# A change to a kernel

A Trainium2 kernel in Tile for eight cores. Each change is traced through the code before it is run; then its result is given, and at the end why.

## The inputs

From the reference program:

~~~python
kernel_name = 'mk_xattn_ffn_d1_seqx_r4_282c24'
~~~

The reference program's inputs, by name, type and shape, before any split over the cores:

~~~text
x: bfloat16 [32, 256, 256]
ctx_1024: bfloat16 [32, 120, 256]
L0_xattn_Wq: bfloat16 [256, 256]
L0_xattn_Wk: bfloat16 [256, 256]
L0_xattn_Wv: bfloat16 [256, 256]
L0_xattn_Wp: bfloat16 [256, 256]
L0_xattn_bp: bfloat16 [256]
L0_ffn_norm_weight: bfloat16 [256]
L0_ffn_router_weight: bfloat16 [16, 256]
L0_ffn_router_bias: bfloat16 [16]
L0_ffn_fc1_weight: bfloat16 [16, 1024, 256]
L0_ffn_fc1_bias: bfloat16 [16, 1024]
L0_ffn_fc2_weight: bfloat16 [16, 256, 1024]
L0_ffn_fc2_bias: bfloat16 [16, 256]
~~~

## The kernel

This version passes the check below. Parts that the changes do not touch are left out, as marked.

~~~python
# ... lines 1 to 4 stand in the diff
BF = mybir.dt.bfloat16
F32 = mybir.dt.float32
F16 = mybir.dt.float16
I32 = mybir.dt.int32
U32 = mybir.dt.uint32
CORES = ("core_a", "core_b", "hbm")
GROUP = [list(range(8))]
# ... lines 12 to 19 stand in the diff
        "ctx_1024": (CORES, None, None),
        "L0_ffn_fc1_weight": (CORES, None, None),
        "L0_ffn_fc1_bias": (CORES, None),
        "L0_ffn_fc2_weight": (CORES, None, None),
        "L0_ffn_fc2_bias": (CORES, None),
    }
def kernel(tc, ins, outs):
    nc = tc.nc
    V, S, G, T = nc.vector, nc.scalar, nc.gpsimd, nc.tensor
# ... lines 29 to 59 stand in the diff
        nc.sync.dma_start(out=rb[:], in_=ins["L0_ffn_router_bias"].rearrange("(o d) -> o d", o=1))
        wn = sb.tile([128, 4, 2048], BF, name="wn", tag="wnsel")
        w1n = [wn[:, e].rearrange("p (c d) -> p c d", c=8) for e in range(2)]
        w2n = [wn[:, 2 + e].rearrange("p (c f) -> p c f", c=2) for e in range(2)]
        b1 = sb.tile([128, 2, 8], BF, name="b1")
        b1f = sb.tile([128, 2, 8], F32, name="b1f")
        b2 = sb.tile([1, 2, 256], BF, name="b2")
        for e in range(2):
            nc.sync.dma_start(out=w1n[e], in_=ins["L0_ffn_fc1_weight"][e].rearrange("(p c) d -> p c d", c=8))
# ... lines 69 to 86 stand in the diff
        V.tensor_scalar(out=pm[:, 0:1], in0=pidx[:], scalar1=16, scalar2=None, op0=ALU.bitwise_and)
        V.tensor_scalar(out=pm[:, 1:2], in0=pidx[:], scalar1=0x38, scalar2=7, op0=ALU.bitwise_and, op1=ALU.logical_shift_left)
        V.tensor_scalar(out=pm[:, 2:3], in0=pidx[:], scalar1=7, scalar2=None, op0=ALU.bitwise_and)
        pmf = sb.tile([128, 4], F32, name="pmf")
        V.tensor_copy(pmf[:, 0:3], pm[:, 0:3])
        meo = sb.tile([128, 2], F32, name="meo")
        V.tensor_scalar(out=meo[:, 0:1], in0=pmf[:, 0:1], scalar1=-1.0 / 16, scalar2=1.0, op0=ALU.mult, op1=ALU.add)
        V.tensor_scalar(out=meo[:, 1:2], in0=pmf[:, 0:1], scalar1=1.0 / 16, scalar2=None, op0=ALU.mult)
        ctxT = sb.tile([128, 2, 4, 120], BF, name="ctxT")
        for c in range(2):
            tp = m_ps([128, 4, 120], BF, "ctp")
            for b in range(4):
                T.transpose(tp[:, b, :], ctx[:, b, c * 128:(c + 1) * 128], ident[0:120, 0:120])
            S.copy(ctxT[:, c], tp[:])
        kT = sb.tile([128, 2, 2, 480], BF, name="kT")
        for oc in range(2):
            kp = m_ps([128, 480], F32, "kp")
            for kc in range(2):
                T.matmul(kp[:], lhsT=wk_[:, kc, oc * 128:(oc + 1) * 128], rhs=ctxT[:, kc].rearrange("p b s -> p (b s)"), start=(kc == 0), stop=(kc == 1))
            V.tensor_scalar(out=kT[:, oc, 0], in0=kp[:], scalar1=meo[:, 0:1], scalar2=None, op0=ALU.mult)
            S.activation(out=kT[:, oc, 1], in_=kp[:], func=AF.Copy, scale=meo[:, 1:2])
        wqc = sb.tile([128, 2, 256], BF, name="wqc")
        cm = m_ps([128, 256], F32, "cm")
        for kc in range(2):
            T.matmul(cm[:], lhsT=onesb[:], rhs=wq[:, kc], start=(kc == 0), stop=(kc == 1))
        for kc in range(2):
            V.scalar_tensor_tensor(out=wqc[:, kc], in0=cm[:], scalar=-1.0 / 256, in1=wq[:, kc], op0=ALU.mult, op1=ALU.add)
# ... lines 114 to 126 left out
        G.memset(vz[:, :, :, 16:17], 1.0)
        pb = [None] * 4
        def stage_q(b):
# ... lines 130 to 137 left out
            tp = m_ps([128, 2, 256], BF, "xtp")
# ... lines 139 to 154 left out
        def stage_v(b):
            vp = m_ps([120, 256], F32, "vp")
            for kc in range(2):
                T.matmul(vp[:], lhsT=ctxT[:, kc, b, :], rhs=wv[:, kc], start=(kc == 0), stop=(kc == 1))
            V.tensor_copy(vz[:, b, :, 0:16], vp[:].rearrange("p (h d) -> p h d", d=16))
        smT = sb.tile([128, 2, 18], F32, name="smT")
        wr = sb.tile([128, 2, 16], F32, name="wr")
        wrb = sb.tile([128, 2, 2, 16], BF, name="wrb")
        Rv = sb.tile([128, 16], F32, name="Rv")
# ... lines 164 to 168 left out
        def stage_router():
            tp = m_ps([128, 2, 18], BF, "smtp")
# ... lines 171 to 183 left out
            V.tensor_tensor(out=sq[:], in0=wc[:], in1=wc[:], op=ALU.mult)
            rp = m_ps([128, 16], F32, "wnorm")
            for c in range(2):
                T.matmul(rp[:], lhsT=onesf[:], rhs=sq[:, c], start=(c == 0), stop=(c == 1))
            rs = sb.tile([128, 16], F32, name="rs")
            V.tensor_scalar(out=rs[:], in0=rp[:], scalar1=16.2 * 16.2, scalar2=1e-12, op0=ALU.mult, op1=ALU.add)
            G.tensor_tensor(out=Rv[:], in0=rs[:], in1=half[:], op=ALU.pow)
            wp_ps = m_ps([128, 2, 256], BF, "wptp")
            for dc in range(2):
                for kc in range(2):
                    T.transpose(wp_ps[:, dc, kc * 128:(kc + 1) * 128], wpx[:, kc, dc * 128:(dc + 1) * 128], ident[:])
            V.tensor_copy(wpT[:], wp_ps[:])
            pw = m_ps([128, 2, 16], F32, "pw")
            for kc in range(2):
                n = 0
                for dc in range(2):
                    for a in range(2):
                        T.matmul(pw[:, kc, :], lhsT=wpT[:, dc, kc * 128:(kc + 1) * 128], rhs=wrb[:, dc, a, :], start=(n == 0), stop=(n == 3))
# ... lines 202 to 204 left out
            split(wpx[:, :, 256:272], wpx[:, :, 272:288], pws[:])
            bpT = sb.tile([128, 2], BF, name="bpT")
            V.tensor_copy(bpT[:], smT[:, :, 17])
            bw = m_ps([1, 16], F32, "bw")
            n = 0
            for dc in range(2):
                for a in range(2):
                    T.matmul(bw[:], lhsT=bpT[:, dc:dc + 1], rhs=wrb[:, dc, a, :], start=(n == 0), stop=(n == 3))
# ... lines 213 to 216 left out
            rbp = m_ps([128, 16], F32, "rbp")
            T.matmul(rbp[:], lhsT=onesb[0:1, :], rhs=rb[:], start=True, stop=True)
            V.tensor_copy(rbb[:], rbp[:])
        rsum = sb.tile([128, 8, 16], F32, name="rsum")
        OT = sb.tile([128, 8, 2, 128], BF, name="OT", tag="otres")
        x1 = sb.tile([128, 8, 256], F32, name="x1")
        st2 = sb.tile([128, 8, 6], F32, name="st2")
        mv2 = sb.tile([128, 8, 2], F32, name="mv2")
        u2 = sb.tile([128, 8], F32, name="u2")
# ... lines 226 to 231 stand in the diff
            for oc in range(2):
                for hf in range(2):
                    sp = s_ps("sp")
                    for par in range(2):
                        for ii in range(2):
                            r0 = 32 * (2 * hf + ii)
                            T.matmul(sp[0:120, ii, par * 256:(par + 1) * 256], lhsT=kT[r0:r0 + 32, oc, par, b * 120:(b + 1) * 120], rhs=qT[r0:r0 + 32, oc, b * 256:(b + 1) * 256], start=True, stop=True)
                    h0 = oc * 8 + hf * 4
                    S.activation(out=P[:, h0:h0 + 4, :], in_=sp[0:120].rearrange("p a (c q) -> p (a c) q", c=2), func=AF.Exp, scale=SCALE)
            pb[b] = P
        def stage_o(b):
            P = pb[b]
            for h2 in range(2):
                t = 2 * b + h2
                op = m_ps([128, 16, 17], F32, "op")
                for h in range(16):
                    T.matmul(op[:, h, :], lhsT=P[:, h, h2 * 128:(h2 + 1) * 128], rhs=vz[:, b, h, :], start=True, stop=True)
                On = wk.tile([128, 16, 16], BF, name="On")
                V.reciprocal(rsum[:, t, :], op[:, :, 16])
                V.tensor_tensor(out=On[:], in0=op[:, :, 0:16], in1=rsum[:, t, :].unsqueeze(2).to_broadcast([128, 16, 16]), op=ALU.mult)
                ot = m_ps([128, 2, 128], BF, "otp")
                for c in range(2):
                    T.transpose(ot[:, c, :], On[:, c * 8:(c + 1) * 8, :].rearrange("p h d -> p (h d)"), ident[:])
                V.tensor_copy(OT[:, t], ot[:])
        def stage_x1(t):
            xp = m_ps([128, 288], F32, "xp")
            T.matmul(xp[:], lhsT=onesb[0:1, :], rhs=bpx[:], start=True, stop=False)
            for c in range(2):
                T.matmul(xp[:], lhsT=xT[:, c, t * 128:(t + 1) * 128], rhs=ix[:, c], start=False, stop=False)
            for c in range(2):
                T.matmul(xp[:], lhsT=OT[:, t, c, :], rhs=wpx[:, c], start=False, stop=(c == 1))
            S.copy(x1[:, t, :], xp[:, 0:256])
            V.bn_stats(out=st2[:, t, :], in_=xp[:, 0:256])
            V.bn_aggr(out=mv2[:, t, :], in_=st2[:, t, :])
            V.tensor_reduce(out=rl[:, t, :], in_=xp[:, 256:288].rearrange("p (a e) -> p e a", a=2), axis=AX.X, op=ALU.add)
            G.tensor_scalar(out=u2[:, t:t + 1], in0=mv2[:, t, 1:2], scalar1=1.0 + EPS, scalar2=EPS * EPS, op0=ALU.mult, op1=ALU.add)
            G.tensor_tensor(out=s2[:, t:t + 1], in0=u2[:, t:t + 1], in1=mhalf[:, t:t + 1], op=ALU.pow)
            V.tensor_scalar(out=lg[:, t, :], in0=rl[:, t, :], scalar1=s2[:, t:t + 1], scalar2=None, op0=ALU.mult)
            V.tensor_scalar(out=rows[:, t, 0:256], in0=x1[:, t, :], scalar1=mv2[:, t, 0:1], scalar2=s2[:, t:t + 1], op0=ALU.subtract, op1=ALU.mult)
# ... lines 271 to 275 left out
        def stage_prob(t0, n):
            ts = slice(t0, t0 + n)
            V.tensor_tensor(out=lb[:, ts], in0=lg[:, ts], in1=rbb[:].unsqueeze(1).to_broadcast([128, n, 16]), op=ALU.add)
            V.tensor_reduce(out=mx[:, ts], in_=lb[:, ts], axis=AX.X, op=ALU.max)
            V.tensor_tensor(out=lb[:, ts], in0=lb[:, ts], in1=mx[:, ts].unsqueeze(2).to_broadcast([128, n, 16]), op=ALU.subtract)
            S.activation(out=pe[:, ts], in_=lb[:, ts], func=AF.Exp)
# ... lines 282 to 414 stand in the diff
                    for dc in range(2):
                        T.transpose(tp[:, dc, :], gt[:, e, g, dc * 128:(dc + 1) * 128], ident[:])
# ... lines 417 to 423 stand in the diff
                    for k in range(2):
                        fc = 2 * f2 + k
# ... lines 426 to 478 stand in the diff
~~~

## The check

Each version is built for the chip and then run in the instruction-level simulator with its race detector on. The run must end, and the outputs must be finite and agree with the reference within bounds. A version can fail by a data race, a semaphore race, a deadlock, NaN or inf, wrong values, a read of memory that it has not written, or a refusal by the build. The simulator fills memory that was never written with NaN and refuses most reads of bytes that still belong to an earlier tile. Tile gives a tile its slot at its first write; tiles of one tag take their slots in the order in which the code first writes them, while other ready work may be reordered; a deadlock over slots is found when the kernel is built. The race detector takes semaphore waits and drains, with what follows from them, as order. Queue order serves between TensorE's matmuls and transposes, except in the row-tile case below; on another engine it does not order a compute instruction's write after an earlier compute instruction's read, whatever the distance. It also counts as data races, when nothing orders them, two engines on one PSUM bank and 32-partition quadrant, reads included; two matmuls from different row tiles of one tiling mode into one bank and quadrant; and two Pool instructions in which different Q7 cores both read or both write the same 16 partitions, the cores being counted from each operand's start partition. A wait on an engine's compute instruction covers its earlier compute instructions. Most reads of SBUF or PSUM bytes last written under another tensor's name are refused, padding included.

## Change 1, to the kernel above

~~~diff
--- before.py
+++ after.py
@@ -1,4 +1,6 @@
+import concourse.replica_groups as rgs
 from concourse import mybir, bass
+from concourse.libnrt import PhysicalAddress
 AF = mybir.ActivationFunctionType
 ALU = mybir.AluOpType
 AX = mybir.AxisListType
@@ -12,8 +14,9 @@
 SCALE = 0.25
 EPS = 1e-5
 ROW = 272
-YROW = 264
-NROUNDS = 7
+YROW = 260
+NROUNDS = 6
+FIRST = (0.02, 0.05, 0.075, 0.095, 0.115, 0.14, 0.2)
 def input_shard_spec():
     return {
         "x": (CORES, None, None),
@@ -29,31 +32,33 @@
     out = outs[0]
     pid = V.partition_id()
     zrows = nc.dram_tensor("zrows", [8, 128, 8, ROW], BF)
-    ydr = [nc.dram_tensor(f"ydr{e}", [8, 128, 4, YROW], BF) for e in range(2)]
-    with tc.sbuf_pool(name="sb", bufs=1) as sb, tc.sbuf_pool(name="wk", bufs=2) as wk, \
+    ydr = [nc.dram_tensor(f"ydr{e}", [4097, YROW], BF) for e in range(2)]
+    with nc.allow_low_precision(reason="counts up to 128 are exact in bf16"), tc.sbuf_pool(name="sb", bufs=1) as sb, tc.sbuf_pool(name="wk", bufs=2) as wk, \
             tc.psum_pool(name="ps", bufs=1) as pp:
         def m_ps(shape, dt=F32, name="m"):
             return pp.tile(shape, dt, name=name, tag="m", bufs=4)
         def s_ps(name="s"):
             return pp.tile([128, 2, 512], F32, name=name, tag="s", bufs=2)
         xt = sb.tile([128, 4, 2, 256], BF, name="xt")
-        xin = ins["x"]
-        for b in range(4):
-            nc.sync.dma_start(out=xt[:, b], in_=xin[b].rearrange("(p h) d -> p h d", h=2))
         wq = sb.tile([128, 2, 256], BF, name="wq")
         wk_ = sb.tile([128, 2, 256], BF, name="wk_")
         wv = sb.tile([128, 2, 256], BF, name="wv")
         wpx = sb.tile([128, 2, 288], BF, name="wpx")
         ctx = sb.tile([120, 4, 256], BF, name="ctx")
         small = sb.tile([18, 256], BF, name="small")
+        xin = ins["x"]
+        wsrc = lambda n: ins["L0_xattn_" + n].rearrange("(c k) m -> k c m", c=2)
         nc.scalar.dma_start(out=ctx[:], in_=ins["ctx_1024"].rearrange("b s d -> s b d"))
-        nc.scalar.dma_start(out=wk_[:], in_=ins["L0_xattn_Wk"].rearrange("(c k) m -> k c m", c=2))
-        nc.scalar.dma_start(out=wq[:], in_=ins["L0_xattn_Wq"].rearrange("(c k) m -> k c m", c=2))
-        nc.scalar.dma_start(out=wv[:], in_=ins["L0_xattn_Wv"].rearrange("(c k) m -> k c m", c=2))
-        nc.scalar.dma_start(out=wpx[:, :, 0:256], in_=ins["L0_xattn_Wp"].rearrange("(c k) m -> k c m", c=2))
-        nc.sync.dma_start(out=small[0:16, :], in_=ins["L0_ffn_router_weight"][:, :])
-        nc.sync.dma_start(out=small[16:17, :], in_=ins["L0_ffn_norm_weight"].rearrange("(o d) -> o d", o=1))
-        nc.sync.dma_start(out=small[17:18, :], in_=ins["L0_xattn_bp"].rearrange("(o d) -> o d", o=1))
+        nc.sync.dma_start(out=xt[:, 0], in_=xin[0].rearrange("(p h) d -> p h d", h=2))
+        nc.scalar.dma_start(out=wk_[:], in_=wsrc("Wk"))
+        nc.sync.dma_start(out=wq[:], in_=wsrc("Wq"))
+        for b in range(1, 4):
+            nc.sync.dma_start(out=xt[:, b], in_=xin[b].rearrange("(p h) d -> p h d", h=2))
+        nc.scalar.dma_start(out=wv[:], in_=wsrc("Wv"))
+        nc.scalar.dma_start(out=small[0:16, :], in_=ins["L0_ffn_router_weight"][:, :])
+        nc.scalar.dma_start(out=small[16:17, :], in_=ins["L0_ffn_norm_weight"].rearrange("(o d) -> o d", o=1))
+        nc.scalar.dma_start(out=small[17:18, :], in_=ins["L0_xattn_bp"].rearrange("(o d) -> o d", o=1))
+        nc.sync.dma_start(out=wpx[:, :, 0:256], in_=wsrc("Wp"))
         bpx = sb.tile([1, 288], BF, name="bpx")
         nc.sync.dma_start(out=bpx[:, 0:256], in_=ins["L0_xattn_bp"].rearrange("(o d) -> o d", o=1))
         rb = sb.tile([1, 16], BF, name="rb")
@@ -69,18 +74,18 @@
             nc.sync.dma_start(out=w2n[e], in_=ins["L0_ffn_fc2_weight"][e].rearrange("(c p) f -> p c f", c=2))
         nc.sync.dma_start(out=b1[:], in_=ins["L0_ffn_fc1_bias"].rearrange("e (p c) -> p e c", c=8))
         nc.sync.dma_start(out=b2[:], in_=ins["L0_ffn_fc2_bias"].rearrange("(o e) d -> o e d", o=1))
+        onesb = sb.tile([128, 128], BF, name="onesb")
+        V.memset(onesb[:], 1.0)
         onesf = sb.tile([128, 128], F32, name="onesf")
         V.memset(onesf[:], 1.0)
-        onesb = sb.tile([128, 128], BF, name="onesb")
-        V.memset(onesb[:], 1.0)
+        ident = sb.tile([128, 128], BF, name="ident")
+        G.affine_select(out=ident[:], in_=onesb[:], pattern=[[-1, 128]], compare_op=ALU.is_equal, fill=0.0, base=0, channel_multiplier=1)
         identf = sb.tile([128, 128], F32, name="identf")
         G.affine_select(out=identf[:], in_=onesf[:], pattern=[[-1, 128]], compare_op=ALU.is_equal, fill=0.0, base=0, channel_multiplier=1)
-        ident = sb.tile([128, 128], BF, name="ident")
-        G.tensor_copy(ident[:], identf[:])
         ix = sb.tile([128, 2, 288], BF, name="ix")
         G.memset(ix[:, :, 0:256], 0.0)
         for c in range(2):
-            G.tensor_copy(ix[:, c, c * 128:(c + 1) * 128], identf[:])
+            G.tensor_copy(ix[:, c, c * 128:(c + 1) * 128], ident[:])
         pidx = sb.tile([128, 1], I32, name="pidx")
         G.iota(pidx[:], pattern=[[0, 1]], base=0, channel_multiplier=1)
         pm = sb.tile([128, 4], I32, name="pm")
@@ -226,6 +231,8 @@
         s2 = sb.tile([128, 8], F32, name="s2")
         rl = sb.tile([128, 8, 16], F32, name="rl")
         lg = sb.tile([128, 8, 16], F32, name="lg")
+        lge = sb.tile([128, 16, 8], F32, name="lge")
+        x1r = sb.tile([128, 8, 256], F32, name="x1r")
         rows = sb.tile([128, 8, ROW], BF, name="rows")
         def stage_s(b):
             P = wk.tile([120, 16, 256], BF, name="P", tag="big")
@@ -282,133 +289,263 @@
             V.tensor_reduce(out=sm[:, ts], in_=pe[:, ts], axis=AX.X, op=ALU.add)
             V.reciprocal(rs_[:, ts], sm[:, ts])
             V.tensor_tensor(out=rows[:, ts, 256:272], in0=pe[:, ts], in1=rs_[:, ts].unsqueeze(2).to_broadcast([128, n, 16]), op=ALU.mult)
+        def stage_rot(b):
+            for g in range(4):
+                u0 = 2 * (b ^ g)
+                gsl = slice(32 * g, 32 * g + 32)
+                V.tensor_copy(lge[gsl, :, u0:u0 + 2], lg[gsl, 2 * b:2 * b + 2, :].rearrange("p t e -> p e t"))
         stage_q(0)
+        stage_q(1)
         stage_s(0)
         stage_v(0)
+        stage_q(2)
+        stage_q(3)
+        stage_s(1)
+        stage_o(0)
+        stage_v(1)
         stage_router()
-        for b in range(1, 4):
-            stage_q(b)
-            stage_s(b)
-            stage_v(b)
-            stage_o(b - 1)
-            stage_x1(2 * b - 2)
-            stage_x1(2 * b - 1)
-            if b == 2:
-                stage_prob(0, 4)
+        stage_v(2)
+        stage_v(3)
+        stage_s(2)
+        stage_o(1)
+        stage_x1(0)
+        stage_x1(1)
+        stage_rot(0)
+        stage_s(3)
+        stage_o(2)
+        stage_x1(2)
+        stage_x1(3)
+        stage_rot(1)
         stage_o(3)
+        stage_x1(4)
+        stage_x1(5)
+        stage_rot(2)
         stage_x1(6)
         stage_x1(7)
-        fin = sb.tile([128, 8, 2048], BF, name="fin")
+        stage_rot(3)
+        bd = sb.tile([128, 128], F32, name="bd")
+        V.memset(bd[:], 0.0)
+        V.memset(bd[0:64, 0:64], 1.0)
+        V.memset(bd[64:128, 64:128], 1.0)
+        bdp = sb.tile([128, 128], BF, name="bdp")
+        V.tensor_copy(bdp[:], bd[:])
+        bdn = sb.tile([128, 128], BF, name="bdn")
+        V.tensor_scalar(out=bdn[:], in0=bd[:], scalar1=-1.0, scalar2=None, op0=ALU.mult)
+        tri = sb.tile([128, 128], BF, name="tri")
+        G.affine_select(out=tri[:], in_=bdp[:], pattern=[[1, 128]], compare_op=ALU.is_gt, fill=0.0, base=0, channel_multiplier=-1)
+        Re = sb.tile([128, 1], F32, name="Re")
+        for e in range(2):
+            ps_ = slice(64 * e, 64 * e + 64)
+            V.tensor_copy(Re[ps_], Rv[ps_, bass.ds(pid * 2 + e, 1)])
+        NT = 7
+        NDV = 4
+        k7 = sb.tile([128, NT], F32, name="k7")
+        G.iota(k7[:], pattern=[[1, NT]], base=1, channel_multiplier=0, allow_small_or_imprecise_dtypes=True)
+        ftab = sb.tile([128, NT], F32, name="ftab")
+        for k in range(NT):
+            V.memset(ftab[:, k:k + 1], FIRST[k])
+        dfirst = sb.tile([128, NT], F32, name="dfirst")
+        edges = (-1.0,) + FIRST + (1.0,)
+        for k in range(NT):
+            V.memset(dfirst[:, k:k + 1], edges[k + 1] - edges[k])
+        dwid = sb.tile([128, NT], F32, name="dwid")
+        for k in range(NT):
+            V.memset(dwid[:, k:k + 1], (edges[k + 2] - edges[k + 1]) - (edges[k + 1] - edges[k]))
+        thr = sb.tile([128, NT], F32, name="thr")
+        V.memset(thr[:, 0:NDV], 511.5)
+        V.memset(thr[:, NDV:NT], -7169.0)
+        T1 = sb.tile([128, NT], F32, name="T1")
+        V.tensor_scalar(out=T1[:], in0=ftab[:], scalar1=Re[:], scalar2=None, op0=ALU.mult)
+        sv = sb.tile([128, 4, 128], F16, name="sv")
+        G.iota(sv[:], pattern=[[1, 4], [4, 128]], base=0, channel_multiplier=0, allow_small_or_imprecise_dtypes=True)
+        scol = sb.tile([128, 4], F32, name="scol")
+        G.iota(scol[:], pattern=[[1, 4]], base=0, channel_multiplier=4, allow_small_or_imprecise_dtypes=True)
+        scolh = sb.tile([128, 4], F32, name="scolh")
+        V.tensor_scalar(out=scolh[:], in0=scol[:], scalar1=0.5, scalar2=None, op0=ALU.add)
+        cu = sb.tile([128, 4], F16, name="cu")
+        V.tensor_copy(cu[:, 0:2], pmf[:, 1:3])
+        V.tensor_scalar(out=cu[:, 2:4], in0=pmf[:, 1:3], scalar1=-1.0, scalar2=None, op0=ALU.mult)
+        oneb = sb.tile([16, 16], F32, name="oneb")
+        V.memset(oneb[:], 1.0)
+        bd16 = sb.tile([16, 16], F32, name="bd16")
+        G.affine_select(out=bd16[:], in_=oneb[:], pattern=[[0, 16]], compare_op=ALU.is_ge, fill=0.0, base=-8, channel_multiplier=1)
+        em = sb.tile([16, 2], F32, name="em")
+        V.tensor_copy(em[:, 1:2], bd16[:, 0:1])
+        V.tensor_scalar(out=em[:, 0:1], in0=bd16[:, 0:1], scalar1=-1.0, scalar2=1.0, op0=ALU.mult, op1=ALU.add)
+        tri16 = sb.tile([16, 16], F32, name="tri16")
+        sh16 = sb.tile([16, 16], F32, name="sh16")
+        V.tensor_scalar(out=tri16[:, 0:8], in0=oneb[:, 0:8], scalar1=em[:, 0:1], scalar2=None, op0=ALU.mult)
+        V.tensor_scalar(out=tri16[:, 8:16], in0=oneb[:, 0:8], scalar1=em[:, 1:2], scalar2=None, op0=ALU.mult)
+        G.affine_select(out=tri16[:], in_=tri16[:], pattern=[[1, 16]], compare_op=ALU.is_gt, fill=0.0, base=0, channel_multiplier=-1)
+        G.affine_select(out=sh16[:], in_=tri16[:], pattern=[[-1, 16]], compare_op=ALU.is_equal, fill=0.0, base=1, channel_multiplier=1)
+        V.tensor_tensor(out=sh16[:], in0=identf[0:16, 0:16], in1=sh16[:], op=ALU.subtract)
+        rcol = sb.tile([16, 1], F32, name="rcol")
+        rci = sb.tile([16, 1], I32, name="rci")
+        V.tensor_scalar(out=rci[:], in0=pidx[0:16], scalar1=7, scalar2=9, op0=ALU.bitwise_and, op1=ALU.logical_shift_left)
+        V.tensor_copy(rcol[:], rci[:])
+        iopos = sb.tile([128, 128], BF, name="iopos")
+        G.iota(iopos[:], pattern=[[1, 128]], base=0, channel_multiplier=0, allow_small_or_imprecise_dtypes=True)
+        posc = sb.tile([128, 2], F32, name="posc")
+        G.iota(posc[:, 0:1], pattern=[[0, 1]], base=0, channel_multiplier=1, allow_small_or_imprecise_dtypes=True)
+        V.tensor_scalar(out=posc[:, 1:2], in0=posc[:, 0:1], scalar1=-4096.0, scalar2=None, op0=ALU.add)
+        nullr = sb.tile([1, YROW], BF, name="nullr")
+        V.memset(nullr[:], 0.0)
+        V.memset(nullr[:, 257:258], -1.0)
+        for e in range(2):
+            nc.sync.dma_start(out=ydr[e][4096:4097, :], in_=nullr[:])
+        fin = sb.tile([128, 8, 8, 256], BF, name="fin")
+        G.memset(fin[:], 0.0)
         L = sb.tile([128, 128], F32, name="L")
-        ball = sb.tile([1, 8, 128], F32, name="ball")
-        with tc.collective(replica_groups=GROUP, shared_outs=[L[:], zrows[:], ball[:], ydr[0][:], ydr[1][:], fin[:]], sems=6) as cc:
+        SN = sb.tile([16, 16], F32, name="SN")
+        yv = [ydr[e][0:4096, :].rearrange("(r p g) f -> p r (g f)", r=8, g=4) for e in range(2)]
+        with tc.collective(replica_groups=GROUP, shared_outs=[L[:], zrows[:], SN[:], ydr[0][:], ydr[1][:], fin[:]], sems=9) as cc:
             lgt = m_ps([128, 128], F32, "lgt")
-            lge = sb.tile([128, 16, 8], F32, name="lge")
-            V.tensor_copy(lge[:], lg[:].rearrange("p t e -> p e t"))
             T.transpose(lgt[:], lge[:].rearrange("p e t -> p (e t)"), identf[:])
             lgs = sb.tile([128, 128], F32, name="lgs")
             V.tensor_copy(lgs[:], lgt[:])
             i0 = cc.remote_dma_broadcast_einops(L[:], lgs[:], remote_sem=cc.sems[0], rearrange="R (S e t) f -> S (e R t) f", sizes={"e": 2, "t": 8})
-            stage_prob(4, 4)
+            stage_prob(0, 8)
             zr = zrows[:].rearrange("r p t f -> p r (t f)")
             i1 = cc.remote_dma_broadcast_einops(zr, rows[:].rearrange("p t f -> p (t f)"), remote_sem=cc.sems[1], repeat="R p f -> S p R f")
+            for g in range(4):
+                gsl = slice(32 * g, 32 * g + 32)
+                if g == 0:
+                    nc.sync.dma_start(out=x1r[gsl], in_=x1[gsl])
+                else:
+                    for v in range(4):
+                        w = v ^ g
+                        nc.sync.dma_start(out=x1r[gsl, 2 * v:2 * v + 2], in_=x1[gsl, 2 * w:2 * w + 2])
             cc.wait_inc(cc.sems[0], i0, acquire=[L[:]])
-            bd = sb.tile([128, 128], F32, name="bd")
-            V.memset(bd[:], 0.0)
-            V.memset(bd[0:64, 0:64], 1.0)
-            V.memset(bd[64:128, 64:128], 1.0)
-            tri = sb.tile([128, 128], F32, name="tri")
-            G.affine_select(out=tri[:], in_=bd[:], pattern=[[1, 128]], compare_op=ALU.is_gt, fill=0.0, base=0, channel_multiplier=-1)
-            kv = sb.tile([128, 7], F32, name="kv")
-            G.iota(kv[:], pattern=[[1, 7]], base=1, channel_multiplier=0, allow_small_or_imprecise_dtypes=True)
             lo = sb.tile([128, 1], F32, name="lo")
-            step = sb.tile([128, 1], F32, name="step")
-            for e in range(2):
-                ps_ = slice(64 * e, 64 * e + 64)
-                V.tensor_scalar(out=lo[ps_], in0=Rv[ps_, bass.ds(pid * 2 + e, 1)], scalar1=-1.0, scalar2=None, op0=ALU.mult)
-                V.tensor_scalar(out=step[ps_], in0=Rv[ps_, bass.ds(pid * 2 + e, 1)], scalar1=2.0 / 8, scalar2=None, op0=ALU.mult)
-            Tt = sb.tile([128, 7], F32, name="Tt")
-            cnt = sb.tile([128, 7], F32, name="cnt")
-            junk = sb.tile([128, 128], F32, name="junk")
-            ge = sb.tile([128, 7], F32, name="ge")
-            nge = sb.tile([128, 1], F32, name="nge")
+            V.tensor_scalar(out=lo[:], in0=Re[:], scalar1=-1.0, scalar2=None, op0=ALU.mult)
+            Tt = T1
+            wid = None
             for r in range(NROUNDS):
-                V.tensor_scalar(out=Tt[:], in0=kv[:], scalar1=step[:], scalar2=lo[:], op0=ALU.mult, op1=ALU.add)
-                for k in range(7):
-                    V.tensor_scalar(out=junk[:], in0=L[:], scalar1=Tt[:, k:k + 1], scalar2=0.0, op0=ALU.is_ge, op1=ALU.add, accum_out=cnt[:, k:k + 1])
-                tot = m_ps([128, 7], F32, "tot")
-                T.matmul(tot[:], lhsT=bd[:], rhs=cnt[:], start=True, stop=True)
-                V.tensor_scalar(out=ge[:], in0=tot[:], scalar1=511.5, scalar2=0.0, op0=ALU.is_ge, op1=ALU.add, accum_out=nge[:])
-                V.scalar_tensor_tensor(out=lo[:], in0=nge[:], scalar=step[:], in1=lo[:], op0=ALU.mult, op1=ALU.add)
-                V.tensor_scalar(out=step[:], in0=step[:], scalar1=0.125, scalar2=None, op0=ALU.mult)
+                cnt = wk.tile([128, NT], BF, name="cnt")
+                for k in range(NT):
+                    if k < NDV:
+                        junk = wk.tile([128, 128], BF, name=f"junk{k}")
+                        V.tensor_scalar(out=junk[:], in0=L[:], scalar1=Tt[:, k:k + 1], scalar2=0.0, op0=ALU.is_ge, op1=ALU.add, accum_out=cnt[:, k:k + 1])
+                    else:
+                        junk = wk.tile([128, 128], BF, name=f"junk{k}")
+                        S.activation(out=junk[:], in_=L[:], func=AF.Sign, bias=Tt[:, k:k + 1], scale=-1.0, accum_out=cnt[:, k:k + 1])
+                tot = m_ps([128, NT], F32, "tot")
+                T.matmul(tot[:, 0:NDV], lhsT=bdp[:], rhs=cnt[:, 0:NDV], start=True, stop=True)
+                T.matmul(tot[:, NDV:NT], lhsT=bdn[:], rhs=cnt[:, NDV:NT], start=True, stop=True)
+                ge = wk.tile([128, NT], F32, name="ge")
+                nge = wk.tile([128, 1], F32, name="nge")
+                if r == 0:
+                    V.tensor_tensor(out=ge[:], in0=tot[:], in1=thr[:], op=ALU.is_ge)
+                    jk = wk.tile([128, NT], F32, name="jk")
+                    ac = sb.tile([128, 2], F32, name="ac")
+                    V.scalar_tensor_tensor(out=jk[:], in0=ge[:], scalar=1.0, in1=dfirst[:], op0=ALU.mult, op1=ALU.mult, accum_out=ac[:, 0:1])
+                    jk2 = wk.tile([128, NT], F32, name="jk2")
+                    V.scalar_tensor_tensor(out=jk2[:], in0=ge[:], scalar=1.0, in1=dwid[:], op0=ALU.mult, op1=ALU.mult, accum_out=ac[:, 1:2])
+                    st = sb.tile([128, NROUNDS], F32, name="st")
+                    V.tensor_scalar(out=lo[:], in0=ac[:, 0:1], scalar1=Re[:], scalar2=lo[:], op0=ALU.mult, op1=ALU.add)
+                    V.tensor_scalar(out=ac[:, 1:2], in0=ac[:, 1:2], scalar1=edges[1] - edges[0], scalar2=Re[:], op0=ALU.add, op1=ALU.mult)
+                    for q in range(1, NROUNDS):
+                        V.tensor_scalar(out=st[:, q:q + 1], in0=ac[:, 1:2], scalar1=8.0 ** -q, scalar2=None, op0=ALU.mult)
+                else:
+                    V.scalar_tensor_tensor(out=ge[:], in0=tot[:], scalar=1.0, in1=thr[:], op0=ALU.mult, op1=ALU.is_ge, accum_out=nge[:])
+                    V.scalar_tensor_tensor(out=lo[:], in0=nge[:], scalar=st[:, r:r + 1], in1=lo[:], op0=ALU.mult, op1=ALU.add)
+                if r + 1 < NROUNDS:
+                    Tt = wk.tile([128, NT], F32, name="Tt")
+                    V.tensor_scalar(out=Tt[:], in0=k7[:], scalar1=st[:, r + 1:r + 2], scalar2=lo[:], op0=ALU.mult, op1=ALU.add)
             M = sb.tile([128, 128], F32, name="M")
-            V.tensor_scalar(out=M[:], in0=L[:], scalar1=lo[:], scalar2=None, op0=ALU.is_ge)
+            nb_ = sb.tile([128, 1], BF, name="nb_")
+            V.tensor_scalar(out=M[:], in0=L[:], scalar1=lo[:], scalar2=0.0, op0=ALU.is_ge, op1=ALU.add, accum_out=nb_[:])
             C = sb.tile([128, 128], F32, name="C")
             V.tensor_tensor_scan(out=C[:], data0=M[:], data1=M[:], initial=0.0, op0=ALU.add, op1=ALU.bypass)
             bxp = m_ps([128, 1], F32, "bxp")
-            T.matmul(bxp[:], lhsT=tri[:], rhs=C[:, 127:128], start=True, stop=True)
-            Bx = sb.tile([128, 2], F32, name="Bx")
+            T.matmul(bxp[:], lhsT=tri[:], rhs=nb_[:], start=True, stop=True)
+            Bx = sb.tile([128, 3], F32, name="Bx")
             V.tensor_copy(Bx[:, 0:1], bxp[:])
-            V.tensor_tensor(out=Bx[:, 1:2], in0=Bx[:, 0:1], in1=C[:, 127:128], op=ALU.add)
-            C16 = sb.tile([128, 130], F16, name="C16")
-            V.tensor_scalar(out=C16[:, 0:128], in0=C[:], scalar1=Bx[:, 0:1], scalar2=2047.0, op0=ALU.add, op1=ALU.min)
-            V.tensor_copy(C16[:, 128:130], pmf[:, 1:3])
-            sv = sb.tile([128, 4, 128], F16, name="sv")
-            G.iota(sv[:], pattern=[[1, 4], [4, 128]], base=0, channel_multiplier=0, allow_small_or_imprecise_dtypes=True)
-            scol = sb.tile([128, 4], F32, name="scol")
-            G.iota(scol[:], pattern=[[1, 4]], base=0, channel_multiplier=4, allow_small_or_imprecise_dtypes=True)
+            V.tensor_tensor(out=Bx[:, 1:2], in0=Bx[:, 0:1], in1=nb_[:], op=ALU.add)
+            V.tensor_copy(Bx[:, 2:3], nb_[:])
+            C16 = sb.tile([128, 128], F16, name="C16")
+            N16 = sb.tile([128, 128], F16, name="N16")
             oh1 = sb.tile([128, 4, 128], F16, name="oh1")
-            oh = sb.tile([128, 4, 128], F16, name="oh")
+            oh2 = sb.tile([128, 4, 128], F16, name="oh2")
+            V.tensor_scalar(out=oh2[:], in0=sv[:], scalar1=Bx[:, 0:1], scalar2=None, op0=ALU.is_ge)
+            V.tensor_scalar(out=C16[:], in0=C[:], scalar1=Bx[:, 0:1], scalar2=2047.0, op0=ALU.add, op1=ALU.min)
             V.tensor_scalar(out=oh1[:], in0=sv[:], scalar1=Bx[:, 1:2], scalar2=None, op0=ALU.is_ge)
-            V.scalar_tensor_tensor(out=oh[:], in0=sv[:], scalar=Bx[:, 0:1], in1=oh1[:], op0=ALU.is_ge, op1=ALU.subtract)
-            idxin = sb.tile([128, 2, 4], F32, name="idxin")
+            V.tensor_scalar(out=N16[:], in0=C16[:], scalar1=-1.0, scalar2=None, op0=ALU.mult)
+            acc = sb.tile([128, 2, 4], F32, name="acc")
+            v_i = sb.tile([128, 2, 4], I32, name="v_i")
+            w_i = sb.tile([128, 2, 4], I32, name="w_i")
+            rowi = sb.tile([128, 2, 4], I32, name="rowi")
+            idxf = sb.tile([128, 2, 4], F32, name="idxf")
             ct = sb.tile([128, 2, 4, 2], F32, name="ct")
-            rowi = sb.tile([128, 2, 4], I32, name="rowi")
-            rowf = sb.tile([128, 2, 4], F32, name="rowf")
-            qpos = sb.tile([128, 2, 4], F32, name="qpos")
+            ctu = sb.tile([128, 2, 2], F32, name="ctu")
+            cti = sb.tile([128, 2, 4], I32, name="cti")
+            ctp = m_ps([128, 2, 4, 2], F32, "ctp")
             gt = sb.tile([128, 2, 4, ROW], BF, name="gt")
             zflat = zrows[:].rearrange("r p t f -> (r p t) f")
+            gps = []
             for e in range(2):
+                es = slice(64 * e, 64 * e + 64)
+                gp = m_ps([128, 4, 128], F32, "gp")
+                gps.append(gp)
                 for g in range(4):
-                    gp = m_ps([128, 130], F32, "gp")
-                    T.matmul(gp[:], lhsT=oh[64 * e:64 * e + 64, g, :], rhs=C16[64 * e:64 * e + 64, :], start=True, stop=True)
-                    V.tensor_scalar(out=junk[:], in0=gp[:, 0:128], scalar1=scol[:, g:g + 1], scalar2=0.0, op0=ALU.is_le, op1=ALU.add, accum_out=idxin[:, e, g:g + 1])
-                    V.tensor_copy(ct[:, e, g, :], gp[:, 128:130])
-                V.scalar_tensor_tensor(out=rowf[:, e], in0=idxin[:, e], scalar=8.0, in1=ct[:, e, :, 0], op0=ALU.mult, op1=ALU.add)
-                V.tensor_tensor(out=rowf[:, e], in0=rowf[:, e], in1=ct[:, e, :, 1], op=ALU.add)
-                V.tensor_copy(rowi[:, e], rowf[:, e])
-                V.scalar_tensor_tensor(out=qpos[:, e], in0=ct[:, e, :, 1], scalar=128.0, in1=ct[:, e, :, 0], op0=ALU.mult, op1=ALU.add)
-                V.tensor_tensor(out=qpos[:, e], in0=qpos[:, e], in1=idxin[:, e], op=ALU.add)
-            bxt = m_ps([1, 128], F32, "bxt")
-            T.transpose(bxt[:], Bx[:, 0:1], identf[:])
-            bxs = sb.tile([1, 128], F32, name="bxs")
-            V.tensor_copy(bxs[:], bxt[:])
-            i2 = cc.remote_dma_broadcast_einops(ball[:], bxs[:], remote_sem=cc.sems[2], repeat="R p f -> S p R f")
+                    T.matmul(gp[:, g, :], lhsT=oh2[es, g, :], rhs=C16[es, :], start=True, stop=False)
+                    T.matmul(gp[:, g, :], lhsT=oh1[es, g, :], rhs=N16[es, :], start=False, stop=True)
+                    T.matmul(ctp[:, e, g, :], lhsT=oh2[es, g, :], rhs=cu[es, 0:2], start=True, stop=False)
+                    T.matmul(ctp[:, e, g, :], lhsT=oh1[es, g, :], rhs=cu[es, 2:4], start=False, stop=True)
+            for e in range(2):
+                gp = gps[e]
+                for g in range(4):
+                    junk = wk.tile([128, 128], BF, name=f"jc{g}")
+                    if g % 2 == 0:
+                        V.tensor_scalar(out=junk[:], in0=gp[:, g, :], scalar1=scol[:, g:g + 1], scalar2=0.0, op0=ALU.is_le, op1=ALU.add, accum_out=acc[:, e, g:g + 1])
+                    else:
+                        S.activation(out=junk[:], in_=gp[:, g, :], func=AF.Sign, bias=scolh[:, g:g + 1], scale=-1.0, accum_out=acc[:, e, g:g + 1])
+                if e == 0:
+                    V.tensor_copy(ct[:], ctp[:])
+                    V.tensor_scalar(out=ctu[:], in0=ct[:, :, 1::2, 1], scalar1=512.0, scalar2=None, op0=ALU.add)
+                    V.tensor_copy(cti[:], ct[:, :, :, 0])
+                V.scalar_tensor_tensor(out=v_i[:, e, 0::2], in0=acc[:, e, 0::2], scalar=8.0, in1=ct[:, e, 0::2, 1], op0=ALU.mult, op1=ALU.add)
+                V.scalar_tensor_tensor(out=v_i[:, e, 1::2], in0=acc[:, e, 1::2], scalar=4.0, in1=ctu[:, e, :], op0=ALU.mult, op1=ALU.add)
+                V.tensor_scalar(out=w_i[:, e], in0=v_i[:, e], scalar1=7, scalar2=6, op0=ALU.logical_shift_right, op1=ALU.bitwise_and)
+                V.tensor_tensor(out=w_i[:, e], in0=w_i[:, e], in1=v_i[:, e], op=ALU.bitwise_xor)
+                V.tensor_tensor(out=rowi[:, e], in0=w_i[:, e], in1=cti[:, e], op=ALU.add)
             cc.wait_inc(cc.sems[1], i1, acquire=[zrows[:]])
             for e in range(2):
                 for g in range(4):
                     G.indirect_dma_start(out=gt[:, e, g, :], out_offset=None, in_=zflat, in_offset=bass.IndirectOffsetOnAxis(ap=rowi[:, e, g:g + 1].bitcast(U32), axis=0))
+                V.tensor_copy(idxf[:, e, 0::2], acc[:, e, 0::2])
+                V.tensor_scalar(out=idxf[:, e, 1::2], in0=acc[:, e, 1::2], scalar1=0.5, scalar2=64.0, op0=ALU.mult, op1=ALU.add)
+            bxt = m_ps([1, 2, 128], F32, "bxt")
+            T.transpose(bxt[:, 0, :], Bx[:, 0:1], identf[:])
+            T.transpose(bxt[:, 1, :], Bx[:, 2:3], identf[:])
+            bxs = sb.tile([1, 16, 2, 8], F32, name="bxs")
+            V.tensor_copy(bxs[:].rearrange("o a v u -> o v a u"), bxt[:].rearrange("o v (a u) -> o v a u", u=8))
+            i2 = cc.remote_dma_broadcast_einops(SN[:], bxs[:].rearrange("o a v u -> o (a v u)"), remote_sem=cc.sems[2], rearrange="R o (e S v) -> S (o e R) v", sizes={"e": 2, "v": 16})
             V.tensor_copy(b1f[:], b1[:])
             w1T = [sb.tile([128, 2, 8, 128], BF, name=f"w1T{e}") for e in range(2)]
             w2T = [sb.tile([128, 8, 256], BF, name=f"w2T{e}") for e in range(2)]
-            for e in range(2):
+            def stage_w(e):
                 for dc in range(2):
                     tp = m_ps([128, 8, 128], BF, "w1tp")
                     for fc in range(8):
                         T.transpose(tp[:, fc, :], w1n[e][:, fc, dc * 128:(dc + 1) * 128], ident[:])
-                    S.activation(out=w1T[e][:, dc], in_=tp[:], func=AF.Copy, scale=smT[:, dc, 16:17])
+                    if e == 0:
+                        S.activation(out=w1T[e][:, dc], in_=tp[:], func=AF.Copy, scale=smT[:, dc, 16:17])
+                    else:
+                        V.tensor_scalar(out=w1T[e][:, dc], in0=tp[:], scalar1=smT[:, dc, 16:17], scalar2=None, op0=ALU.mult)
                 w2v = w2n[e].rearrange("p c (f k) -> p c k f", k=8)
                 for hf in range(2):
                     tp = m_ps([128, 4, 256], BF, "w2tp")
                     for f4 in range(4):
                         for dc in range(2):
                             T.transpose(tp[:, f4, dc * 128:(dc + 1) * 128], w2v[:, dc, hf * 4 + f4, :], ident[:])
-                    S.copy(w2T[e][:, hf * 4:hf * 4 + 4, :], tp[:])
+                    (S.copy if e == 0 else V.tensor_copy)(w2T[e][:, hf * 4:hf * 4 + 4, :], tp[:])
             ysb = [sb.tile([128, 4, YROW], BF, name=f"ysb{e}") for e in range(2)]
             gate = sb.tile([128, 2, 4], F32, name="gate")
             incs = []
+            stage_w(0)
             for e in range(2):
-                G.memset(ysb[e][:, :, 256:264], 0.0)
+                V.memset(ysb[e][:, :, 258:260], 0.0)
                 xe = wk.tile([128, 2, 512], BF, name="xe")
                 for g in range(4):
                     tp = m_ps([128, 2, 128], BF, "xetp")
@@ -417,7 +554,7 @@
                     V.tensor_copy(xe[:, :, g * 128:(g + 1) * 128], tp[:])
                 V.tensor_copy(gate[:, e], gt[:, e, :, bass.ds(pid * 2 + (256 + e), 1)].rearrange("p g o -> p (g o)"))
                 V.tensor_copy(ysb[e][:, :, 256], gate[:, e])
-                V.tensor_copy(ysb[e][:, :, 258:260].bitcast(F32), qpos[:, e].unsqueeze(2))
+                V.tensor_copy(ysb[e][:, :, 257], idxf[:, e])
                 hT = wk.tile([128, 8, 512], BF, name="hT", tag="big")
                 for f2 in range(4):
                     hp = s_ps("hp")
@@ -426,53 +563,78 @@
                         for dc in range(2):
                             T.matmul(hp[:, k, :], lhsT=w1T[e][:, dc, fc, :], rhs=xe[:, dc, :], start=(dc == 0), stop=(dc == 1))
                         S.activation(out=hT[:, fc, :], in_=hp[:, k, :], func=AF.Gelu, bias=b1f[:, e, fc:fc + 1], scale=1.0)
+                if e == 0:
+                    stage_w(1)
                 for g in range(4):
                     yp = m_ps([128, 256], F32, "yp")
                     T.matmul(yp[:], lhsT=onesb[0:1, :], rhs=b2[:, e, :], start=True, stop=False)
                     for fc in range(8):
                         T.matmul(yp[:], lhsT=hT[:, fc, g * 128:(g + 1) * 128], rhs=w2T[e][:, fc, :], start=False, stop=(fc == 7))
                     V.tensor_scalar(out=ysb[e][:, g, 0:256], in0=yp[:], scalar1=gate[:, e, g:g + 1], scalar2=None, op0=ALU.mult)
-                incs.append(cc.remote_dma_broadcast_einops(ydr[e][:].rearrange("r p g f -> p r (g f)"), ysb[e][:].rearrange("p g f -> p (g f)"), remote_sem=cc.sems[3 + e], repeat="R p f -> S p R f"))
-            cc.wait_inc(cc.sems[2], i2, acquire=[ball[:]])
-            stf = sb.tile([1, 2, 8], F32, name="stf")
+                incs.append(cc.remote_dma_broadcast_einops(yv[e], ysb[e][:].rearrange("p g f -> p (g f)"), remote_sem=cc.sems[3 + e], repeat="R p f -> S p R f"))
+            cc.wait_inc(cc.sems[2], i2, acquire=[SN[:]])
+            csp = m_ps([16, 8], F32, "csp")
+            T.matmul(csp[:], lhsT=tri16[:], rhs=SN[:, 8:16], start=True, stop=True)
+            cs = sb.tile([16, 8], F32, name="cs")
+            V.tensor_copy(cs[:], csp[:])
+            base = sb.tile([16, 8], F32, name="base")
+            V.scalar_tensor_tensor(out=base[:], in0=SN[:, 0:8], scalar=rcol[:], in1=cs[:], op0=ALU.add, op1=ALU.subtract)
+            dlp = m_ps([16, 8], F32, "dlp")
+            T.matmul(dlp[:], lhsT=sh16[:], rhs=base[:], start=True, stop=True)
+            dl = sb.tile([16, 8, 2], F32, name="dl")
+            nm = sb.tile([16, 8, 2], F32, name="nm")
             for e in range(2):
-                bview = ball[:].rearrange("o r (e c t) -> o e r (c t)", e=2, t=8)[:, e]
-                V.tensor_scalar(out=stf[:, e], in0=bview[:, :, bass.ds(pid * 8, 1)].rearrange("o r x -> o (r x)"), scalar1=384.0, scalar2=None, op0=ALU.min)
-            roff = sb.tile([1, 8], F32, name="roff")
-            G.iota(roff[:], pattern=[[512, 8]], base=0, channel_multiplier=0, allow_small_or_imprecise_dtypes=True)
-            V.tensor_tensor(out=stf[:], in0=stf[:], in1=roff[:].unsqueeze(1).to_broadcast([1, 2, 8]), op=ALU.add)
-            sti = sb.tile([1, 2, 8], I32, name="sti")
-            V.tensor_copy(sti[:], stf[:])
-            io16 = sb.tile([128, 1024], F16, name="io16")
-            G.iota(io16[:], pattern=[[1, 1024]], base=0, channel_multiplier=0, allow_small_or_imprecise_dtypes=True)
-            c1k = sb.tile([128, 8], F32, name="c1k")
-            G.iota(c1k[:], pattern=[[1024, 8]], base=0, channel_multiplier=0, allow_small_or_imprecise_dtypes=True)
+                V.tensor_scalar(out=dl[:, :, e], in0=dlp[:], scalar1=em[:, e:e + 1], scalar2=None, op0=ALU.mult)
+                V.tensor_scalar(out=nm[:, :, e], in0=SN[:, 8:16], scalar1=em[:, e:e + 1], scalar2=None, op0=ALU.mult)
+            H = sb.tile([16, 8, 128], F32, name="H")
+            V.tensor_tensor(out=H[:], in0=iopos[0:16].unsqueeze(1).to_broadcast([16, 8, 128]), in1=cs[:].unsqueeze(2).to_broadcast([16, 8, 128]), op=ALU.is_ge)
+            rwp = m_ps([128, 8, 2], F32, "rwp")
+            for u in range(8):
+                T.matmul(rwp[:, u, :], lhsT=H[:, u, :], rhs=dl[:, u, :], start=True, stop=True)
+            ttp = m_ps([128, 8, 2], F32, "ttp")
+            T.matmul(ttp[:].rearrange("p u e -> p (u e)"), lhsT=onesf[0:16, :], rhs=nm[:].rearrange("p u e -> p (u e)"), start=True, stop=True)
+            vld = sb.tile([128, 8, 2], F32, name="vld")
+            V.tensor_scalar(out=vld[:], in0=ttp[:], scalar1=posc[:, 0:1], scalar2=None, op0=ALU.is_gt)
+            lr = sb.tile([128, 8, 2], F32, name="lr")
+            V.scalar_tensor_tensor(out=lr[:], in0=rwp[:], scalar=posc[:, 1:2], in1=vld[:], op0=ALU.add, op1=ALU.mult)
+            lri = sb.tile([128, 8, 2], I32, name="lri")
+            V.tensor_scalar(out=lri[:], in0=lr[:], scalar1=4096.0, scalar2=None, op0=ALU.add)
             win = sb.tile([128, 2, 8, YROW], BF, name="win")
-            Sel = [sb.tile([128, 8, 1024], BF, name="Sel0"), sb.tile([128, 8, 1024], BF, name="Sel1", tag="wnsel")]
+            Sel = sb.tile([128, 2, 8, 128], BF, name="Sel")
             rel = sb.tile([128, 2, 8], F32, name="rel")
             for e in range(2):
                 cc.wait_inc(cc.sems[3 + e], incs[e], acquire=[ydr[e][:]])
-                yflat = ydr[e][:].rearrange("r p g f -> (r p g) f")
-                for k in range(8):
-                    eng = nc.sync
-                    r = eng.value_load(sti[0:1, e, k:k + 1], min_val=512 * k, max_val=512 * k + 384)
-                    eng.dma_start(out=win[:, e, k, :], in_=yflat[bass.ds(r, 128), :])
-                V.tensor_scalar(out=rel[:, e], in0=win[:, e, :, 258:260].bitcast(F32).rearrange("p k o -> p (k o)"), scalar1=c1k[:, bass.ds(pid, 1)], scalar2=None, op0=ALU.subtract)
-                for k in range(8):
-                    V.tensor_scalar(out=Sel[e][:, k, :], in0=io16[:], scalar1=rel[:, e, k:k + 1], scalar2=None, op0=ALU.is_equal)
+                for u in range(8):
+                    G.indirect_dma_start(out=win[:, e, u, :], out_offset=None, in_=ydr[e][:, :], in_offset=bass.IndirectOffsetOnAxis(ap=lri[:, u, e:e + 1].bitcast(U32), axis=0))
             gs = sb.tile([128, 8], F32, name="gs")
             rg_ = sb.tile([128, 8], F32, name="rg_")
-            res = sb.tile([128, 8, 256], BF, name="res", tag="otres")
-            for t in range(8):
+            def stage_c(u):
                 cp = m_ps([128, 257], F32, "cp")
                 for e in range(2):
-                    for k in range(8):
-                        T.matmul(cp[:], lhsT=Sel[e][:, k, t * 128:(t + 1) * 128], rhs=win[:, e, k, 0:257], start=(e == 0 and k == 0), stop=(e == 1 and k == 7))
-                V.tensor_scalar(out=gs[:, t:t + 1], in0=cp[:, 256:257], scalar1=1e-38, scalar2=None, op0=ALU.max)
-                V.reciprocal(rg_[:, t:t + 1], gs[:, t:t + 1])
-                V.scalar_tensor_tensor(out=res[:, t, :], in0=cp[:, 0:256], scalar=rg_[:, t:t + 1], in1=x1[:, t, :], op0=ALU.mult, op1=ALU.add)
-            i5 = cc.remote_dma_broadcast_einops(fin[:], res[:].rearrange("p t d -> p (t d)"), remote_sem=cc.sems[5], repeat="R p f -> S p R f")
-            cc.wait_inc(cc.sems[5], i5, acquire=[fin[:]])
-        for r in range(8):
-            eng = nc.sync if r % 2 == 0 else nc.scalar
-            eng.dma_start(out=out[4 * r:4 * r + 4].rearrange("b (p h) d -> p b (h d)", h=2), in_=fin[:, r, :].rearrange("p (b f) -> p b f", b=4))
+                    V.tensor_copy(rel[:, e, u:u + 1], win[:, e, u, 257:258])
+                    V.tensor_scalar(out=Sel[:, e, u, :], in0=iopos[:], scalar1=rel[:, e, u:u + 1], scalar2=None, op0=ALU.is_equal)
+                    T.matmul(cp[:], lhsT=Sel[:, e, u, :], rhs=win[:, e, u, 0:257], start=(e == 0), stop=(e == 1))
+                V.tensor_scalar(out=gs[:, u:u + 1], in0=cp[:, 256:257], scalar1=1e-38, scalar2=None, op0=ALU.max)
+                V.reciprocal(rg_[:, u:u + 1], gs[:, u:u + 1])
+                V.scalar_tensor_tensor(out=fin[:, 0, u, :], in0=cp[:, 0:256], scalar=rg_[:, u:u + 1], in1=x1r[:, u, :], op0=ALU.mult, op1=ALU.add)
+            for v in range(4):
+                stage_c(2 * v)
+                stage_c(2 * v + 1)
+                us = slice(2 * v, 2 * v + 2)
+                for arm in tc.SwitchCoreId([mybir.EngineType.Pool], n=128):
+                    rank = arm.logical % 8
+                    b0 = arm.logical - rank
+                    phys = rgs.logical_to_physical_core_id(b0)
+                    pa = PhysicalAddress.from_phys(phys)
+                    if rank != 0:
+                        cc.remote_dma(fin[:, rank, us, :], fin[:, 0, us, :], remote_sem=cc.sems[5 + v], pid=pa.pnc, routing_id=pa.rid, dma_engine_mask=rgs.get_dma_mask_from_physical(arm.pa.phys, phys))
+                    else:
+                        if v == 0:
+                            cc.wait_entry_barrier(synchronizes=[fin[:]])
+                        n = sum(bin(rgs.get_dma_mask_from_physical(rgs.logical_to_physical_core_id(b0 + k), arm.pa.phys)).count("1") for k in range(1, 8))
+                        cc.wait_inc(cc.sems[5 + v], n, acquire=[fin[:, :, us, :]])
+                for g in range(4):
+                    b = v ^ g
+                    eng = nc.sync if g % 2 == 0 else nc.scalar
+                    ov = out.rearrange("(r b) (p h) d -> p b r (h d)", b=4, h=2)
+                    eng.dma_start(out=ov[32 * g:32 * g + 32, b], in_=fin[32 * g:32 * g + 32, :, us, :].rearrange("p r h d -> p r (h d)"))
~~~

### Trace

1. The hunks, in diff order.
 - Header: two imports, YROW 260, NROUNDS 6, FIRST.
 - Pools and loads: `ydr` becomes [4097, 260] per e, `allow_low_precision` wraps the body, and the input loads are reordered.
 - Constants: `ident` is made by affine_select from `onesb`; `ix` copies from `ident`.
 - New tile `x1r`, with `lge` moved up; `stage_rot`; a new stage order.
 - Before the collective: tables (`Re`, `ftab`, `thr`, `dwid`, `cu`, `tri16`, `sh16`), a null row in `ydr`, `fin` zeroed, `SN` replaces `ball`, sems 6 to 9.
 - Threshold search: counts split between Vector and Scalar, bf16 `cnt`, two matmuls into `tot`.
 - Compaction: `oh1`/`oh2`, one `gp` per e, one shared `ctp`, both tag "m".
 - Starts via `SN`, indirect gathers into `win`, `stage_c`, SwitchCoreId sends, and output DMAs.

2. Threshold arithmetic. Is the Scalar count on the same scale as `thr`? `scale=-1.0` with bias T gives sign(T-L). Summed over 64 partitions of 128 and negated by `bdn`, this is 2n-8192. With n=512 it is -7168 and with n=511 it is -7170; `-7169.0` lies between them. Vector columns use 511.5. Each partition's sum lies within ±128, exact in bf16. First interval: with nge=3, `dfirst` sums to edges[3]+1, so lo = edges[3]·R; `dwid` sums to w[3]-w[0], and adding edges[1]-edges[0] gives w[3]. The last index used is k+2=8, in a 9-long tuple. Rounds 1 to 5 divide by 8 each: 0.02R/32768, comparable to the old 2R/8^7. The arithmetic holds.

3. `tot`: two matmuls with `start=True` into one bank. The second clears bits but not data, as the Trainium skill's PSUM page states, and the first group is already complete. Both use K=128 rows, so one row tile. Closed.

4. `cnt` is written by Vector (columns 0 to 3) and Scalar (4 to 6), and read by both matmuls. Every column has a writer before the read. The `wk` tiles rotate over two slots. Closed.

5. Rotation. For v=8p+t, `(v>>7)&6` is 2·(p>>5), and the xor yields t^2g, undoing `u0 = 2 * (b ^ g)`. For g=1, b=2, u0=6; from t=6 on partition 32, v=262, (262>>7)&6=2, and 262^2=260, which is t=4=2b. `lge` is filled over four g and four b, 32·8 columns each, before the transpose. `x1r` receives all four quadrants by DMA. Good.

6. Compaction, the rewritten matmuls. Every operand has `es = slice(64 * e, 64 * e + 64)`, so e=0 runs in row tile 0 and e=1 in row tile 64, both in 64-row mode with 128 output partitions. `gp` is allocated inside the e loop: [128,4,128] F32 is 2048 bytes, one bank per e. By contrast `ctp = m_ps([128, 2, 4, 2], F32, "ctp")` stands before the loop: 64 bytes per partition, one bank, shared by both e.

7. PE order by hand.
 - e=0, g=0: two into gp0[0], two into ctp[0,0].
 - A middle trip, e=0, g=2: two into gp0[2], two into ctp[0,2].
 - e=0, g=3: two into gp0[3], two into ctp[0,3].
 - e=1, g=0: two into gp1[0] from rows 64 to 127, then two into ctp[1,0] from rows 64 to 127.
 - Last, e=1, g=3: ctp[1,3].

 So ctp[0,3] from row tile 0 and ctp[1,0] from row tile 64 hit one bank, all four quadrants, separated only by two gp1 matmuls. The columns differ, but the conflict is by bank and quadrant. The PSUM page of the Trainium skill says different row tiles may not access one bank at the same time and that software must synchronise them; it measured PSUM_COLLISION for such pairs.

8. Does something order the two? Queue order does not serve across row tiles. Tile gives two TensorE instructions queue order only, even when they share a bank. A wait at gp1's first write would have to follow from ctp[0,3]. First writes under tag "m" run tot (last round), bxp, gp0, ctp, gp1. With four slots, gp1 takes the slot of the last `tot` or another free one, whose Vector readers precede `lo`, `M` and `oh1`. Such a wait is satisfied before any ctp matmul and says nothing about ctp[0,3]. The first reader of ctp, `V.tensor_copy(ct[:], ctp[:])`, comes after both halves. No drain is written between them. The question stays open in the faulty direction: the pair is unordered.

9. Comparison inside the same code. `stage_s` also uses row tiles r0 = 32·(2hf+ii), but `sp[0:120, ii, ...]` puts each ii in its own 2048-byte bank, and each hf has a new `sp`. The old compaction gave every (e, g) its own `gp`. Neither had the `ctp` situation; it is new.

10. Remaining places, briefly.
 - `SN`: 16 rows (e, R), 16 values, matching bxs's (a v u) with a=(e S). Good.
 - `yv` covers 4096 rows; the null row 4096 is written locally, and invalid `lri` gives 4096. In bounds.
 - `ysb` columns 256, 257, 258:260 and 0:256 are all written before the send.
 - `win` is fully gathered before `Sel` is compared.
 - `fin` is zeroed on every core, so the output DMAs on non-zero ranks read written bytes. Whether their outputs are compared is not printed.
 - Sems 5 to 8 carry one step v each, waited for only on rank 0 with a count from the masks.
 - Space: the two old `Sel` tiles and `io16` go, and `x1r`, `H` and the small junk tiles add less.

11. Weighing. Arithmetic, indices and initialisation hold where printed. The shared `ctp` bank, written from row tiles 0 and 64 with no wait between, arises on any order that keeps the written sequence, and precedes the gathers and the combine. A reported PSUM data race is the forecast; what remains uncertain is only an ordering wait the lines do not show.

Verdict before the run: it fails with a data race (chance of passing: 9 in 100).

### Result

The version failed with a data race.

~~~text
concourse.bass_interp.WorkerRaceCondition: Worker process crashed during simulation: 1 (exit code 1), 2 (exit code 1), 3 (exit code 1), 4 (exit code 1), 5 (exit code 1), 6 (exit code 1), 7 (exit code 1), 8 (exit code 1)
Worker 1 raised bass_rust.PsumBankConflict: PSUM bank conflict (core 0): PE WRITE(ctp_1125) and the earlier PE WRITE(ctp_1125) both use PSUM bank 1, partitions 0-31, and nothing orders them: the earlier instruction is PE instruction #726 and engine PE is only synchronized with PE instructions through #705. PSUM collision: two Tensor Engine matmuls from different row tiles (stationary operands at SBUF partitions 0 and 64, tiling mode 64x128) write the same PSUM bank quadrant (partitions 0-127 and 0-127) without ordering. The PE array runs different row tiles of one tiling mode concurrently; on  [cut]
Prior Instruction I-1143 :  PE Matmult out=[dt.float32@ctp_1125_set+6:[[16, 128], [1, 2]]] in=[dt.float16@cu_877_set+2:[[4, 64], [1, 2]], dt.float16@oh1_1111_set+384:[[512, 64], [1, 128]]] start_tensor_calc=False stop_tensor_calc=True tile_size=(64, 128) tile_position=(0, 0) ldweights=False  layer=timed_kernel
Current Instruction I-1147 :  PE Matmult out=[dt.float32@ctp_1125_set+8:[[16, 128], [1, 2]]] in=[dt.float16@cu_877_set+256:[[4, 64], [1, 2]], dt.float16@oh2_1112_set+32768:[[512, 64], [1, 128]]] start_tensor_calc=True stop_tensor_calc=False tile_size=(64, 128) tile_position=(64, 0) ldweights=False  layer=timed_kernel
Prior Instruction Traceback:
File "kernel.py", line 494, in kernel
T.matmul(ctp[:, e, g, :], lhsT=oh1[es, g, :], rhs=cu[es, 2:4], start=False, stop=True)
Current Instruction Traceback:
File "kernel.py", line 493,
~~~

## Trying a fix

Steps 6 to 8 found this. Prior I-1143 writes `ctp` at offset 6, e=0, g=3, from partition 0; current I-1147 writes offset 8, e=1, g=0, from 64. Both use bank 1, and PE is synchronized only through #705, before #726. Each e needs its own bank.

~~~diff
--- before.py
+++ after.py
@@ -480,5 +480,5 @@
             ctu = sb.tile([128, 2, 2], F32, name="ctu")
             cti = sb.tile([128, 2, 4], I32, name="cti")
-            ctp = m_ps([128, 2, 4, 2], F32, "ctp")
+            ctps = [m_ps([128, 4, 2], F32, "ctp") for e in range(2)]
             gt = sb.tile([128, 2, 4, ROW], BF, name="gt")
             zflat = zrows[:].rearrange("r p t f -> (r p t) f")
@@ -491,6 +491,6 @@
                     T.matmul(gp[:, g, :], lhsT=oh2[es, g, :], rhs=C16[es, :], start=True, stop=False)
                     T.matmul(gp[:, g, :], lhsT=oh1[es, g, :], rhs=N16[es, :], start=False, stop=True)
-                    T.matmul(ctp[:, e, g, :], lhsT=oh2[es, g, :], rhs=cu[es, 0:2], start=True, stop=False)
-                    T.matmul(ctp[:, e, g, :], lhsT=oh1[es, g, :], rhs=cu[es, 2:4], start=False, stop=True)
+                    T.matmul(ctps[e][:, g, :], lhsT=oh2[es, g, :], rhs=cu[es, 0:2], start=True, stop=False)
+                    T.matmul(ctps[e][:, g, :], lhsT=oh1[es, g, :], rhs=cu[es, 2:4], start=False, stop=True)
             for e in range(2):
                 gp = gps[e]
@@ -502,5 +502,6 @@
                         S.activation(out=junk[:], in_=gp[:, g, :], func=AF.Sign, bias=scolh[:, g:g + 1], scale=-1.0, accum_out=acc[:, e, g:g + 1])
                 if e == 0:
-                    V.tensor_copy(ct[:], ctp[:])
+                    for j in range(2):
+                        V.tensor_copy(ct[:, j], ctps[j][:])
                     V.tensor_scalar(out=ctu[:], in0=ct[:, :, 1::2, 1], scalar1=512.0, scalar2=None, op0=ALU.add)
                     V.tensor_copy(cti[:], ct[:, :, :, 0])
~~~

Each e now writes its counts into its own padded bank, from one row tile only, and both are copied before `ctu` and `cti`. The two `gp` and two `ctp` tiles fill the four slots of tag "m"; the last takes a slot whose `bxp` reader precedes these matmuls, so no slot deadlock should follow. The total stays at eight banks. The remaining risk is a fault later in the exchange, gathers or core switch that this stop hid. Chance of passing: 77 in 100.

The patched version passed the check.

The run confirms that the conflict is gone and that four tiles fit the slots of tag "m" without deadlock; it was not run on a chip. The patch cures the fault by separating banks and adds no wait between the halves. It gives up one copy out of `ctp` for two, and the spare "m" slot: `bxt` now has to wait for a reader. One word of the try is wrong: each `ctps[e]` receives the row-index parts that `cu` supplies, not counts. No other printed place needs mending.

## Why change 1 failed

The deciding rule is that queue order does not serve between TensorE writes from different row tiles of one tiling mode into one bank and quadrant, disjoint columns or not; the check and the Trainium skill's PSUM page both give it. Before the change, each (e, g) had its own `gp`, which also carried the two index columns copied from `pmf`. A chip is exposed too: that page measured silently wrong sums at 1-2 fp32 columns per matmul, and these write two. Whether this pair overlaps in time there is not run.

The trace in hindsight. The forecast was right. Steps 6 to 8 decided it; step 8's doubt about an unseen wait is settled by the failing run, which found none. With the banks separated, the patched version passed, so no second fault was hidden behind the first.

Step 10 is incomplete, though its comparison holds, in "the two old `Sel` tiles and `io16` go, and `x1r`, `H` and the small junk tiles add less". `Sel1` carried `tag="wnsel"`, shared with `wn`, so it freed nothing: 16384 + 2048 = 18432 bytes go. `x1r` 8192, `H` 4096 and eleven junk names in two slots, 5632, make 17920, but the new 4096-byte `Sel` lifts that to 22016. Removed `ball` gives back 4096, so 22528 go, and among these tiles less is still added than goes. The simulation started, so space was enough.

Step 2's "0.02R/32768" holds for the narrowest first interval; the widest starts at 1.02R. Step 5's "32·8 columns each" is wrong: each copy into `lge` fills 32 partitions and 16·2 = 32 columns, so the four b of one g make its 128 columns; the conclusion that `lge` is filled stands.

To carry over. When matmuls over partition slices such as 64*e are made to share one PSUM tile, compare the stationary start partitions with the bank each output lands in: writes from different row tiles of one tiling mode into one bank and quadrant need separate banks or quadrants, or a real wait or an explicit drain between them, since TensorE queue order does not serve.
